# Re-ordering the closing layer norm's work, the score dots and the last groups' residual rows across the ACT, DVE and Pool streams

A Trainium2 kernel in raw Bass, reviewed for correctness before it was run.

## The reference

~~~python
import numpy as np
import jax
import jax.numpy as jnp
def _softmax(x, axis=-1):
    return jax.nn.softmax(x, axis=axis)
def _gelu(x):
    return jax.nn.gelu(x, approximate=True)
def _silu(x):
    return jax.nn.silu(x)
def _sigmoid(x):
    return jax.nn.sigmoid(x)
def _layernorm(x, axis=-1, eps=1e-05):
    m = jnp.mean(x, axis=axis, keepdims=True)
    v = jnp.var(x, axis=axis, keepdims=True)
    return (x - m) / jnp.sqrt(v + eps)
def _scatter_add(tgt, idx, src, axis=0):
    return tgt.at[idx].add(src)
def _segment_sum(src, seg, n):
    return jax.ops.segment_sum(src, seg, n)
kernel_name = 'mk_adj_resnorm_d2_adj_r2_dcb7cd'
def setup_inputs(seed: int=0):
    np.random.seed(seed)
    _w = jnp.asarray
    def _rec_inputs():
        import jax
        import jax.numpy as jnp
        _gk = jax.random.key(seed)
        x = 7.22e-05 + 1 * jax.random.normal(jax.random.fold_in(_gk, 1), (64, 128, 256), jnp.float32)
        _w = (1.0 + jnp.arange(128, dtype=jnp.float32)) ** (-0.5)
        _w = _w / _w.mean()
        _pij = jnp.clip(0.0625 * _w[:, None] * _w[None, :], 0.0, 1.0)
        _a = jax.random.uniform(jax.random.fold_in(_gk, 2), (64, 128, 128)) < _pij
        _a = jnp.logical_or(_a, jnp.eye(128, dtype=bool))
        _af = _a.astype(jnp.float32)
        _af = _af * jax.random.uniform(jax.random.fold_in(_gk, 3), (64, 128, 128), jnp.float32, 0.05, 1)
        adj = _af
        _nm = jnp.ones((64, 128), dtype=bool)
        nodemask = jnp.where(_nm, 1.0, 0.0).astype(jnp.float32)
        return (x, adj, nodemask)
    x, adj, nodemask = _rec_inputs()
    def _L0_gnn_setup():
        import jax, jax.numpy as jnp
        import numpy as np
        B, N, IN_DIM, ATT_DIM = (2, 4096, 256, 256)
        key = jax.random.key(seed)
        k1, k2, k3, k4 = jax.random.split(key, 4)
        X = jax.random.normal(k1, (B, N, IN_DIM), dtype=jnp.float32)
        adj = jax.random.uniform(k2, (B, N, N), dtype=jnp.float32)
        mask = jnp.ones((B, N), dtype=jnp.float32)
        Wqk = jax.random.normal(k3, (IN_DIM, 2 * ATT_DIM), dtype=jnp.float32) / np.sqrt(IN_DIM)
        Wv = jax.random.normal(k4, (IN_DIM, IN_DIM), dtype=jnp.float32) / np.sqrt(IN_DIM)
        return {'X': X, 'adj': adj, 'mask': mask, 'Wqk': Wqk, 'Wv': Wv}
    _L0_gnn_all = _L0_gnn_setup()
    _L0_gnn_in = {k: v for k, v in _L0_gnn_all.items() if k in ('Wqk', 'Wv')}
    del _L0_gnn_all
    def _L1_gnn_setup():
        import jax, jax.numpy as jnp
        import numpy as np
        EPS_LN = 1e-05
        def hypergraph_conv(x, adj, W, b):
            N, C, _ = adj.shape
            H = (adj != 0).astype(x.dtype)
            w = adj.reshape(N, -1)[:, :C]
            xw = jnp.einsum('ncd,hd->nch', x, W)
            Dn = jnp.einsum('nce,ne->nc', H, w)
            Dn = jnp.where(Dn > 0, 1.0 / Dn, 0.0)
            Be = H.sum(axis=1)
            Be = jnp.where(Be > 0, 1.0 / Be, 0.0)
            m = Be[:, :, None] * jnp.einsum('nce,nch->neh', H, xw)
            out = Dn[:, :, None] * jnp.einsum('nce,neh->nch', H, m)
            return out + b
        def layer_norm(x, g, b):
            mu = jnp.mean(x, axis=-1, keepdims=True)
            var = jnp.var(x, axis=-1, keepdims=True)
            return (x - mu) * jax.lax.rsqrt(var + EPS_LN) * g + b
        key = jax.random.key(seed)
        ks = jax.random.split(key, 4)
        N, C, Din, Dh, Dout = (16, 512, 256, 512, 256)
        x = jax.random.normal(ks[0], (N, C, Din), dtype=jnp.float32)
        adj = jax.random.uniform(ks[1], (N, C, C), dtype=jnp.float32, minval=0.1, maxval=1.0)
        W1 = jax.random.normal(ks[2], (Dh, Din), dtype=jnp.float32) * (1.0 / np.sqrt(Din))
        b1 = jnp.zeros((Dh,), dtype=jnp.float32)
        gamma = jnp.ones((Dh,), dtype=jnp.float32)
        beta = jnp.zeros((Dh,), dtype=jnp.float32)
        W2 = jax.random.normal(ks[3], (Dout, Dh), dtype=jnp.float32) * (1.0 / np.sqrt(Dh))
        b2 = jnp.zeros((Dout,), dtype=jnp.float32)
        return {'x': x, 'adj': adj, 'W1': W1, 'b1': b1, 'gamma': gamma, 'beta': beta, 'W2': W2, 'b2': b2}
    _L1_gnn_all = _L1_gnn_setup()
    _L1_gnn_in = {k: v for k, v in _L1_gnn_all.items() if k in ('W1', 'b1', 'gamma', 'beta', 'W2', 'b2')}
    del _L1_gnn_all
    return {'x': x, 'adj': adj, 'nodemask': nodemask, 'L0_gnn_Wqk': _L0_gnn_in['Wqk'], 'L0_gnn_Wv': _L0_gnn_in['Wv'], 'L1_gnn_W1': _L1_gnn_in['W1'], 'L1_gnn_b1': _L1_gnn_in['b1'], 'L1_gnn_gamma': _L1_gnn_in['gamma'], 'L1_gnn_beta': _L1_gnn_in['beta'], 'L1_gnn_W2': _L1_gnn_in['W2'], 'L1_gnn_b2': _L1_gnn_in['b2']}
def reference(x, adj, nodemask, L0_gnn_Wqk, L0_gnn_Wv, L1_gnn_W1, L1_gnn_b1, L1_gnn_gamma, L1_gnn_beta, L1_gnn_W2, L1_gnn_b2):
    import jax
    import jax.numpy as jnp
    def _L0_gnn_ref(X, adj, mask, Wqk, Wv):
        import jax, jax.numpy as jnp
        import numpy as np
        B, N, IN_DIM, ATT_DIM = (2, 4096, 256, 256)
        qk = X @ Wqk
        q, k = jnp.split(qk, 2, axis=-1)
        v = X @ Wv
        att_dim = q.shape[-1]
        inv_scale = 1.0 / jnp.sqrt(jnp.float32(att_dim))
        k_m = k * mask[:, :, None]
        agg = jnp.einsum('bij,bjd->bid', adj, k_m)
        w = inv_scale * mask * jnp.einsum('bid,bid->bi', q, agg)
        L = jax.nn.softmax(w, axis=1)[:, :, None] * v
        return L
    def _L1_gnn_ref(x, adj, W1, b1, gamma, beta, W2, b2):
        import jax, jax.numpy as jnp
        import numpy as np
        EPS_LN = 1e-05
        def hypergraph_conv(x, adj, W, b):
            N, C, _ = adj.shape
            H = (adj != 0).astype(x.dtype)
            w = adj.reshape(N, -1)[:, :C]
            xw = jnp.einsum('ncd,hd->nch', x, W)
            Dn = jnp.einsum('nce,ne->nc', H, w)
            Dn = jnp.where(Dn > 0, 1.0 / Dn, 0.0)
            Be = H.sum(axis=1)
            Be = jnp.where(Be > 0, 1.0 / Be, 0.0)
            m = Be[:, :, None] * jnp.einsum('nce,nch->neh', H, xw)
            out = Dn[:, :, None] * jnp.einsum('nce,neh->nch', H, m)
            return out + b
        def layer_norm(x, g, b):
            mu = jnp.mean(x, axis=-1, keepdims=True)
            var = jnp.var(x, axis=-1, keepdims=True)
            return (x - mu) * jax.lax.rsqrt(var + EPS_LN) * g + b
        h = jax.nn.relu(hypergraph_conv(x, adj, W1, b1))
        h = layer_norm(h, gamma, beta)
        y = hypergraph_conv(h, adj, W2, b2)
        return y + x
    x = _layernorm(x + _L0_gnn_ref(x, adj, nodemask, L0_gnn_Wqk, L0_gnn_Wv), axis=-1)
    x = _layernorm(x + _L1_gnn_ref(x, adj, L1_gnn_W1, L1_gnn_b1, L1_gnn_gamma, L1_gnn_beta, L1_gnn_W2, L1_gnn_b2), axis=-1)
    return x
_drawn_inputs = setup_inputs
def setup_inputs(seed=0):
    import zlib
    import numpy as np
    out = dict(_drawn_inputs(seed))
    spreads = {'L1_gnn_b1': (0.0, 0.1),
     'L1_gnn_gamma': (1.0, 0.2),
     'L1_gnn_beta': (0.0, 0.1),
     'L1_gnn_b2': (0.0, 0.1)}
    factors = {}
    for name, (base, spread) in spreads.items():
        noise = np.random.default_rng([zlib.crc32(name.encode()), seed]).standard_normal(out[name].shape)
        drawn = base * np.exp(spread * noise) if base else spread * noise
        out[name] = jnp.asarray(drawn.astype(out[name].dtype))
    for name, factor in factors.items():
        out[name] = (out[name] * factor).astype(out[name].dtype)
    return out
~~~

## The kernel before

This version passed the check below.

Parts that the change does not touch are left out, as marked.

~~~python
from contextlib import ExitStack
import concourse.bass as bass
from concourse import mybir
ALU = mybir.AluOpType
ACT = mybir.ActivationFunctionType
F32 = mybir.dt.float32
F32R = mybir.dt.float32r
BF16 = mybir.dt.bfloat16
AX_X = mybir.AxisListType.X
P = 128
EPS = 1e-5
class Group:
    def __init__(self, it, k):
        self.n = it * 2 + k
        self.half = it + k // 2
        self.par = k % 2
def wait(eng, sem, value):
    if isinstance(value, int) and value <= 0:
        return
    eng.wait_ge(sem, value)
def plain(eng, sem):
    eng.wait_ge(sem, 1)
def build_program(nc, x, adj, nodemask, Wqk, Wv, W1, b1, gamma, beta, W2, b2, out):
    B, N, D = x.shape
    DH = W1.shape[0]
    GR = 4
    NG = B // GR
    DC = D // P
    HC = DH // P
    GN = GR * N
    W2N = D + 2
    ALL = (0, 1, 2, 3)
    HALVES = ((0, 1), (2, 3))
    assert N == P and DC == 2 and HC == 4 and GN == 512 and NG % 2 == 0
    with ExitStack() as ctx:
        def sb(name, shape, dt=F32):
            return ctx.enter_context(nc.sbuf_tensor(name, shape, dt))
        def sem(name):
            return ctx.enter_context(nc.semaphore(name))
# ... lines 40 to 124 left out
        ps = ctx.enter_context(nc.psum_tensor("ps", [P, 8, 512], F32))
# ... lines 126 to 134 left out
        LAST_BANK = (0, 1, 2, 3)
# ... lines 136 to 153 left out
        M_LOADS = 3
        block = ctx.enter_context(nc.Block())
        @block.sync
        def _(sp):
            def load(g):
# ... lines 159 to 163 left out
                sp.dma_start(mrow_in[:, g.par], nodemask[rows]).then_inc(m_loaded[g.par], 16)
            def load_over(old, new):
                wait(sp, s["mv1_ready"], old.n + 1)
                wait(sp, s["am_ready"], old.n + 1)
                load(new)
            def store(g):
# ... lines 170 to 427 left out
            w1_transposes()
            pe.wait_ge(s["m_lo_ready"], 1)
            t_product(first)
            w2_transposes()
            s_product(first)
            p_transposes(first)
            pe.wait_ge(s["wv_lo_ready"], 1)
            v_product(first, (0,))
            w_transpose(first)
            v_product(first, (1, 2, 3))
            p_transpose(first)
            g_product(first)
            w2_mean()
            transpose_inputs(Group(0, 1))
            w2_beta()
            pe.wait_ge(s["cbeta_ready"], 1)
            pe.wait_ge(s["w2c_ready"], 1)
            step(Group(0, 0), Group(0, 1), Group(0, 2), None)
            step(Group(0, 1), Group(0, 2), Group(0, 3), Group(0, 0))
            with pe.Fori(1, NG // 2 - 1) as it:
                for k in range(2):
                    step(Group(it, k), Group(it, k + 1), Group(it, k + 2), Group(it - 1, k + 1))
            step(Group(0, NG - 2), Group(0, NG - 1), None, Group(0, NG - 3))
            end = Group(0, NG - 1)
            z_product(end)
            w1_product(end)
            c2_last(Group(0, NG - 2), ALL, end)
            w2_last(end)
            for ks in HALVES:
                c2_last(end, ks)
        @block.scalar
        def _(act):
            def zt_high(g):
                act.wait_ge(s["z_done"], g.n + 1)
                for c in range(DC):
                    nc.scalar.copy(zt_hi[:, c, :], ps_zt[:, c, :]).then_inc(s["zt_hi_ready"], 1)
            def t_copy(n):
                act.wait_ge(s["t_done"], n.n + 1)
                nc.scalar.copy(tt[:], ps_xt).then_inc(s["tt_ready"], 1)
            def hidden(g, by_block=False):
                for hc in range(HC):
                    act.wait_ge(s["w1_done"], g.n * HC + hc + 1)
                    if hc == 0:
                        wait(act, s["h_lo0_ready"], g.n)
                    if hc == 1:
                        wait(act, s["h_lo_ready"], g.n * (HC - 1))
                    nc.scalar.activation(h[:, hc, :], ps[:, W1_BANK[hc], :], ACT.Relu,
                                         bias=vec_cols[:, hc:hc + 1]).then_inc(s["h_ready"], 1)
                    act.wait_ge(s["h_ready"], g.n * HC + hc + 1)
                    nc.scalar.copy(h_hi[:, hc, :], h[:, hc, :]).then_inc(s["h_hi_ready"], 1)
                    if by_block:
                        if hc == 0:
                            act.wait_ge(s["q1_ready"], g.n)
                        nc.scalar.activation(sq[:, hc, :], h[:, hc, :], ACT.Square).then_inc(s["sq_ready"], 1)
                if not by_block:
                    wait(act, s["q1_ready"], g.n)
                    nc.scalar.activation(sq[:], h[:], ACT.Square).then_inc(s["sq_ready"], HC)
            def final_norm(g, ks=ALL):
                act.wait_ge(s["nmr_ready"], g.n * GR + ks[-1] + 1)
                if ks[0] == 0:
                    wait(act, stored[g.par], 16 * g.half)
                for k in ks:
                    nc.scalar.activation(y[:, g.par, k, :], f[:, k, :], ACT.Identity, bias=nmr[:, k:k + 1],
                                         scale=rstd2[:, k:k + 1]).then_inc(s["y_ready"], 1)
            def softmax_exp(n):
                act.wait_ge(s["wbias_ready"], n.n + 1)
                nc.scalar.activation(e_row[:], w_row[:], ACT.Exp, bias=w_bias[:], scale=1.0 / 16.0,
                                     accum_out=e_sum[:]).then_inc(s["e_ready"], 1)
            def u_copy(g, ks=ALL, bank=W2_BANK):
                for k in ks:
                    act.wait_ge(s["w2_done"], g.n * GR + k + 1)
                    if k == 0:
                        wait(act, s["u_ready"], g.n * GR)
                    nc.scalar.copy(u0[:, k, :], ps[:, bank[k], 0:W2N]).then_inc(s["u0_ready"], 1)
            def u_high(g):
                act.wait_ge(s["u_ready"], g.n * GR + GR)
                wait(act, s["c2_done"], g.n * GR)
                nc.scalar.copy(u_hi[:], u[:]).then_inc(s["u_hi_ready"], 1)
            def g_copy(n):
                act.wait_ge(s["g_done"], n.n + 1)
                wait(act, s["c2_done"], n.n * GR - GR)
                nc.scalar.copy(gp[:, n.par], ps_s).then_inc(s["gp_ready"], 1)
            def g_high(n):
                act.wait_ge(s["gp_ready"], n.n + 1)
                nc.scalar.copy(gp_hi[:, n.par], gp[:, n.par]).then_inc(s["gp_hi_ready"], 1)
            def xt_copy(m, parts=("xt", "high")):
                if "xt" in parts:
                    for c in range(DC):
                        act.wait_ge(s["xt_done"], m.n * DC + c + 1)
                        nc.scalar.copy(xt[:, c, :], ps_xt[:, c, :]).then_inc(s["xt_ready"], 1)
                if "high" in parts:
                    for c in range(DC):
                        act.wait_ge(s["xt_ready"], m.n * DC + c + 1)
                        nc.scalar.copy(xt_hi[:, c, :], xt[:, c, :]).then_inc(s["xt_hi_ready"], 1)
            def step(g, n, m, last, old):
                zt_high(g)
                t_copy(n)
                if last:
                    u_high(last)
                hidden(g)
                softmax_exp(n)
                if old:
                    final_norm(old)
                u_copy(g, (0,))
                g_copy(n)
                g_high(n)
                u_copy(g, (1, 2))
                if m:
                    xt_copy(m)
                u_copy(g, (3,))
            def w2_scaled():
                act.wait_ge(s["w2_tr"], 1)
                nc.scalar.copy(w2_t, ps[:, 6:8, :].rearrange("p a (b d) -> p (a b) d", d=D)).then_inc(
                    s["w2t_ready"], 1)
                act.wait_ge(s["vec_ready"], 1)
                for hc in range(HC):
                    off = (hc % 2) * D
                    ins = nc.scalar.activation(w2_g[:, hc, :], ps[:, 6 + hc // 2, off:off + D], ACT.Copy,
                                               scale=vec_cols[:, HC + hc:HC + hc + 1])
                ins.then_inc(s["w2g_ready"], 1)
            act.dma_start(wqk_raw[:], Wqk.rearrange("(c p) a -> p c a", p=P)).then_inc(s["wqk_loaded"], 16)
            act.dma_start(wv_raw[:], Wv.rearrange("(c p) a -> p c a", p=P)).then_inc(s["wv_loaded"], 16)
            first = Group(0, 0)
            xt_copy(first, ("xt",))
            act.wait_ge(s["wqk_tr"], 1)
            nc.scalar.copy(wq_t, ps[:, 4, :].rearrange("p (a d) -> p a d", a=DC)).then_inc(s["wqk_copied"], 1)
            xt_copy(first, ("high",))
            act.wait_ge(s["m_done"], 1)
            nc.scalar.copy(m_hi[:], ps[:, 6, :].rearrange("p (a d) -> p a d", a=DC)).then_inc(s["m_hi_ready"], 1)
            act.wait_ge(s["wv_loaded"], 16)
            nc.scalar.copy(wv_hi[:], wv_raw[:]).then_inc(s["wv_hi_ready"], 1)
            act.wait_ge(s["w1_tr"], 1)
            nc.scalar.copy(w1_hi[:], ps[:, 4:6, :]).then_inc(s["w1_hi_ready"], 1)
            t_copy(first)
            w2_scaled()
            softmax_exp(first)
            g_copy(first)
            g_high(first)
            xt_copy(Group(0, 1))
            act.wait_ge(s["w2beta_done"], 1)
            nc.scalar.copy(cbeta[:], ps[:, 5, 0:D]).then_inc(s["cbeta_ready"], 1)
            act.wait_ge(s["consts_ready"], 1)
            act.wait_ge(s["w2c_ready"], 1)
            nc.scalar.copy(w2_hi[:, :, 0:D], w2_c[:]).then_inc(s["w2_hi_ready"], 1)
            step(Group(0, 0), Group(0, 1), Group(0, 2), None, None)
            step(Group(0, 1), Group(0, 2), Group(0, 3), Group(0, 0), None)
            with act.Fori(1, NG // 2 - 1) as it:
                for k in range(2):
                    step(Group(it, k), Group(it, k + 1), Group(it, k + 2), Group(it - 1, k + 1), Group(it - 1, k))
            step(Group(0, NG - 2), Group(0, NG - 1), None, Group(0, NG - 3), Group(0, NG - 4))
            end = Group(0, NG - 1)
            zt_high(end)
            hidden(end, by_block=True)
            final_norm(Group(0, NG - 3))
            u_copy(end, ALL, LAST_BANK)
            final_norm(Group(0, NG - 2))
            final_norm(end, HALVES[0])
        @block.vector
        def _(dve):
            V = nc.vector
            def w1_low():
                dve.wait_ge(s["w1_hi_ready"], 1)
                V.tensor_tensor(w1_lo[:], ps[:, 4:6, :], w1_hi[:].bitcast(F32), ALU.subtract).then_inc(
                    s["w1_lo_ready"], 1)
            def w2_centred():
                dve.wait_ge(s["w2mean_done"], 1)
                dve.wait_ge(s["w2g_ready"], 1)
                V.tensor_tensor(w2_c[:], w2_g, ps[:, 4, 0:D].unsqueeze(1).to_broadcast([P, HC, D]),
                                ALU.subtract).then_inc(s["w2c_ready"], 1)
            def xt_low(m):
                for c in range(DC):
                    dve.wait_ge(s["xt_hi_ready"], m.n * DC + c + 1)
                    V.tensor_tensor(xt_lo[:, c, :], xt[:, c, :], xt_hi[:, c, :].bitcast(F32),
                                    ALU.subtract).then_inc(s["xt_lo_ready"], 1)
            def final_sum(g, ks=ALL):
                part = slice(ks[0], ks[-1] + 1)
                done = g.n * GR + ks[-1] + 1
                dve.wait_ge(s["c2_done"], done)
                dve.wait_ge(s["base_ready"], g.n + 1)
                if ks[0] == 0:
                    wait(dve, s["y_ready"], g.n * GR)
                V.tensor_tensor(f[:, part], ps_c2[:, part], base[:, part], ALU.add).then_inc(s["f_ready"], len(ks))
            def final_stats(g, ks=ALL):
                part = slice(ks[0], ks[-1] + 1)
                done = g.n * GR + ks[-1] + 1
                dve.wait_ge(s["f_ready"], done)
                for k in ks:
                    ins = V.bn_stats(st2[:, k, :], f[:, k, :])
                ins.then_inc(s["st2_ready"], len(ks))
                plain(dve, s["vec_ready"])
                dve.wait_ge(s["st2_ready"], done)
                for k in ks:
                    ins = V.bn_aggr(mv2[:, k, :], st2[:, k, :])
                ins.then_inc(s["mv2_ready"], len(ks))
                dve.wait_ge(s["mv2_ready"], done)
                V.tensor_scalar(ve2[:, part], mv2[:, part, 1], EPS, None, ALU.add).then_inc(s["ve2_ready"], len(ks))
            def final_bias(g, ks=ALL):
                part = slice(ks[0], ks[-1] + 1)
                dve.wait_ge(s["rstd2_ready"], g.n * GR + ks[-1] + 1)
                V.scalar_tensor_tensor(out=nmr[:, part], in0=mv2[:, part, 0], scalar=-1.0, in1=rstd2[:, part],
                                       op0=ALU.mult, op1=ALU.mult).then_inc(s["nmr_ready"], len(ks))
            def zt_low(g):
                for c in range(DC):
                    dve.wait_ge(s["zt_hi_ready"], g.n * DC + c + 1)
                    V.tensor_tensor(zt_lo[:, c, :], ps_zt[:, c, :], zt_hi[:, c, :].bitcast(F32),
                                    ALU.subtract).then_inc(s["zt_lo_ready"], 1)
            def incidence(m):
                dve.wait_ge(a_loaded[m.par], 16 * (m.half + 1))
                wait(dve, s["pn_ready"], m.n)
                wait(dve, s["ht_done"], m.n)
                V.tensor_scalar(hn[:], a_in[:, m.par], 0.0, None, ALU.not_equal).then_inc(s["hn_ready"], 1)
            def edge_sizes(n):
# ... lines 640 to 651 left out
                dve.wait_ge(s["deg_ready"], n.n + 1)
                V.scalar_tensor_tensor(out=deg1[:], in0=deg[:], scalar=0.0, in1=deg[:], op0=ALU.is_le,
                                       op1=ALU.max).then_inc(s["deg1_ready"], 1)
                dve.wait_ge(s["deg1_ready"], n.n + 1)
                V.reciprocal(deg_inv[:], deg1[:]).then_inc(s["dinv_ready"], 1)
                dve.wait_ge(s["dinv_ready"], n.n + 1)
                V.scalar_tensor_tensor(out=dn[:], in0=deg[:], scalar=0.0, in1=deg_inv[:], op0=ALU.is_gt,
                                       op1=ALU.mult).then_inc(s["dn_ready"], 1)
            def hidden_low(g, hc):
                dve.wait_ge(s["h_hi_ready"], g.n * HC + hc + 1)
                V.tensor_tensor(h_lo[:, hc, :], h[:, hc, :], h_hi[:, hc, :].bitcast(F32),
                                ALU.subtract).then_inc(s["h_lo_ready"], 1)
            def dots(n):
                dve.wait_ge(s["am_ready"], n.n + 1)
                dve.wait_ge(s["s_done"], n.n + 1)
                for k in range(GR):
                    V.tensor_tensor_reduce(dot_junk[:, k, :], ps_s[:, k, :], am[:, k, :], 1.0, 0.0, ALU.mult, ALU.add,
                                           w_col[:, k:k + 1]).then_inc(s["w_ready"], 1)
            def r_scale(n):
                dve.wait_ge(s["pt_done"], n.n + 1)
                dve.wait_ge(s["be_ready"], n.n + 1)
                V.tensor_tensor(rr[:], ps_pt, be[:].unsqueeze(2).to_broadcast([P, GR, N]),
                                ALU.mult).then_inc(s["rr_ready"], 1)
            def softmax_max(n):
                dve.wait_ge(s["wt_done"], n.n + 1)
                V.tensor_tensor(w_row[:], ps[0:GR, 2, 0:N], mrow_in[:, n.par], ALU.mult).then_inc(s["wrow_ready"], 1)
                dve.wait_ge(s["wrow_ready"], n.n + 1)
                V.tensor_reduce(w_max[:], w_row[:], AX_X, ALU.max).then_inc(s["wmax_ready"], 1)
                dve.wait_ge(s["wmax_ready"], n.n + 1)
                V.tensor_scalar(w_bias[:], w_max[:], -1.0 / 16.0, None, ALU.mult).then_inc(s["wbias_ready"], 1)
            def softmax_scale(n):
                dve.wait_ge(s["e_ready"], n.n + 1)
                V.reciprocal(e_inv[:], e_sum[:]).then_inc(s["einv_ready"], 1)
                dve.wait_ge(s["einv_ready"], n.n + 1)
                V.tensor_scalar(p_row[:], e_row[:], e_inv[:], None, ALU.mult).then_inc(s["prow_ready"], 1)
            def residual(n):
                dve.wait_ge(s["pcol_done"], n.n + 1)
                V.tensor_copy(p_col[:], ps[:, 2, N:N + GR]).then_inc(s["pcol_ready"], 1)
                dve.wait_ge(s["pcol_ready"], n.n + 1)
                for k in range(GR):
                    dve.wait_ge(s["v_done"], n.n * GR + k + 1)
                    V.scalar_tensor_tensor(out=r1[:, k, :], in0=ps_v[:, k, :], scalar=p_col[:, k:k + 1],
                                           in1=x_in[:, n.par, k, :], op0=ALU.mult,
                                           op1=ALU.add).then_inc(s["r1_ready"], 1)
            def x1_stats(n):
                for k in range(GR):
                    dve.wait_ge(s["r1_ready"], n.n * GR + k + 1)
                    V.bn_stats(st1[:, k, :], r1[:, k, :]).then_inc(s["st1_ready"], 1)
            def x1_aggregate(n):
                plain(dve, s["vec_ready"])
                dve.wait_ge(s["st1_ready"], n.n * GR + GR)
                for k in range(GR):
                    ins = V.bn_aggr(mv1[:, k, :], st1[:, k, :])
                ins.then_inc(s["mv1_ready"], 1)
                dve.wait_ge(s["mv1_ready"], n.n + 1)
                V.tensor_scalar(ve1[:], mv1[:, :, 1], EPS, None, ALU.add).then_inc(s["ve1_ready"], 1)
            def x1_apply(n):
                dve.wait_ge(s["rstd1_ready"], n.n + 1)
                wait(dve, s["base_ready"], n.n - 1)
                for k in range(GR):
                    V.tensor_scalar(x1[:, n.par, k, :], r1[:, k, :], mv1[:, k, 0:1], rstd1[:, k:k + 1],
                                    ALU.subtract, ALU.mult).then_inc(s["x1_ready"], 1)
            def square_sums(g, q_t):
                dve.wait_ge(s["qt_done"], g.n + 1)
                V.tensor_reduce(ssq[:], q_t, AX_X, ALU.add).then_inc(s["ssq_ready"], 1)
            def square_blocks(g, half):
                dve.wait_ge(s["sq_ready"], g.n * HC + 2 * half + 2)
                V.tensor_tensor(q1[:, half, :], sq[:, 2 * half, :], sq[:, 2 * half + 1, :], ALU.add).then_inc(
                    s["q1_ready"], 1)
                if half == 1:
                    dve.wait_ge(s["q1_ready"], g.n + 2)
                    V.tensor_tensor(q[:], q1[:, 0, :], q1[:, 1, :], ALU.add).then_inc(s["q_ready"], 1)
            def hidden_stats(g, ks=ALL):
                part = slice(ks[0], ks[-1] + 1)
                done = g.n * GR + ks[-1] + 1
                dve.wait_ge(s["u0_ready"], done)
                V.scalar_tensor_tensor(out=hmu2[:, part], in0=u0[:, part, D], scalar=-1.0, in1=u0[:, part, D],
                                       op0=ALU.mult, op1=ALU.mult).then_inc(s["hmu2_ready"], len(ks))
                dve.wait_ge(s["hmu2_ready"], done)
                V.scalar_tensor_tensor(out=hvar[:, part], in0=ssq[:, part], scalar=1.0 / DH, in1=hmu2[:, part],
                                       op0=ALU.mult, op1=ALU.add).then_inc(s["hvar_ready"], len(ks))
                dve.wait_ge(s["hvar_ready"], done)
                V.tensor_scalar(hve[:, part], hvar[:, part], 0.0, EPS, ALU.max, ALU.add).then_inc(
                    s["hve_ready"], len(ks))
            def u_rows(g, ks=ALL, before=None):
                dve.wait_ge(s["rs_ready"], g.n * GR + ks[-1] + 1)
                if before:
                    dve.wait_ge(s["c2_done"], before.n * GR + GR)
                elif ks[0] == 0:
                    wait(dve, s["u_lo_ready"], g.n)
                for k in ks:
                    V.scalar_tensor_tensor(out=u[:, k, :], in0=u0[:, k, 0:D], scalar=rs[:, k:k + 1], in1=cbeta[:],
                                           op0=ALU.mult, op1=ALU.add).then_inc(s["u_ready"], 1)
            def step(g, n, m, last, old):
                zt_low(g)
                if old:
                    final_sum(old)
                if last:
                    u_rows(last)
                degrees(n)
                edge_sizes(n)
                if old:
                    final_stats(old)
                hidden_low(g, 1)
                hidden_low(g, 2)
                dots(n)
                softmax_max(n)
                hidden_low(g, 3)
                r_scale(n)
                if old:
                    final_bias(old)
                softmax_scale(n)
                if m:
                    incidence(m)
                residual(n)
                x1_stats(n)
                x1_aggregate(n)
                x1_apply(n)
                if m:
                    xt_low(m)
                square_sums(g, ps_qt)
                hidden_stats(g)
            first = Group(0, 0)
            dve.wait_ge(s["wqk_tr"], 2)
            V.tensor_copy(wk_t, ps[:, 5, :].rearrange("p (a d) -> p a d", a=DC)).then_inc(s["wqk_copied"], 1)
            incidence(first)
            xt_low(first)
            edge_sizes(first)
            dve.wait_ge(s["m_hi_ready"], 1)
            V.tensor_tensor(m_lo[:], ps[:, 6, :].rearrange("p (a d) -> p a d", a=DC), m_hi[:].bitcast(F32),
                            ALU.subtract).then_inc(s["m_lo_ready"], 1)
            dve.wait_ge(s["vec_tr"], 1)
            V.tensor_copy(vec_cols[:], ps[:, 7, 0:3 * HC]).then_inc(s["vec_ready"], 1)
            degrees(first)
            w1_low()
            dots(first)
            softmax_max(first)
            r_scale(first)
            softmax_scale(first)
            incidence(Group(0, 1))
            residual(first)
            x1_stats(first)
            x1_aggregate(first)
            w2_centred()
            x1_apply(first)
            xt_low(Group(0, 1))
            dve.wait_ge(s["cbeta_ready"], 1)
            step(Group(0, 0), Group(0, 1), Group(0, 2), None, None)
            step(Group(0, 1), Group(0, 2), Group(0, 3), Group(0, 0), None)
            with dve.Fori(1, NG // 2 - 1) as it:
                for k in range(2):
                    step(Group(it, k), Group(it, k + 1), Group(it, k + 2), Group(it - 1, k + 1), Group(it - 1, k))
            step(Group(0, NG - 2), Group(0, NG - 1), None, Group(0, NG - 3), Group(0, NG - 4))
            end = Group(0, NG - 1)
            zt_low(end)
            final_sum(Group(0, NG - 3))
            u_rows(Group(0, NG - 2))
            final_stats(Group(0, NG - 3))
            hidden_low(end, 1)
            final_bias(Group(0, NG - 3))
            square_blocks(end, 0)
            hidden_low(end, 2)
            final_sum(Group(0, NG - 2))
            hidden_low(end, 3)
            square_blocks(end, 1)
            final_stats(Group(0, NG - 2))
            square_sums(end, ps[:, 4, :].rearrange("p (g n) -> p g n", g=GR))
            for ks in HALVES:
                hidden_stats(end, ks)
            final_bias(Group(0, NG - 2))
            for ks in HALVES:
                u_rows(end, ks, Group(0, NG - 2))
            for ks in HALVES:
                final_sum(end, ks)
                final_stats(end, ks)
            final_bias(end, HALVES[0])
            dve.wait_ge(s["rstd2_ready"], end.n * GR + GR)
            dve.wait_ge(stored[end.par], 16 * end.half)
            for k in HALVES[1]:
                V.tensor_scalar(y[:, end.par, k, :], f[:, k, :], mv2[:, k, 0:1], rstd2[:, k:k + 1], ALU.subtract,
                                ALU.mult).then_inc(s["y2_ready"], 1)
        @block.gpsimd
        def _(pool):
            Q = nc.gpsimd
            def setup():
                Q.memset(ident[:], 0.0).then_inc(s["ident_zero"], 1)
                pool.wait_ge(s["ident_zero"], 1)
                Q.affine_select(out=ident[:], in_=ident[:], compare_op=ALU.not_equal, fill=1.0, base=0,
                                pattern=[[-1, P]], channel_multiplier=1).then_inc(s["ident_ready"], 1)
                pool.wait_ge(s["ident_ready"], 1)
                Q.memset(ones[:], 1.0)
                Q.memset(neg_half[:], -0.5)
                Q.tensor_copy(ident_bf[:], ident[:]).then_inc(s["ones_ready"], 1)
                Q.memset(w2_hi[:, :, D:W2N].bitcast(F32), 1.0 / DH)
                Q.memset(w2_lo[:, :, D:W2N].bitcast(F32), 0.0)
                Q.memset(ones_mean[:], 1.0 / DH).then_inc(s["consts_ready"], 1)
            def weight_parts():
                pool.wait_ge(s["wv_hi_ready"], 1)
                Q.tensor_tensor(wv_lo[:], wv_raw[:], wv_hi[:].bitcast(F32), ALU.subtract).then_inc(s["wv_lo_ready"], 1)
                pool.wait_ge(s["vec_ready"], 1)
                Q.tensor_tensor(beta_rows, vec_cols[:, 2 * HC:3 * HC].unsqueeze(2).to_broadcast([P, HC, P]),
                                ones[:].unsqueeze(1).to_broadcast([P, HC, P]), ALU.mult).then_inc(s["beta_ready"], 1)
            def w2_low():
                pool.wait_ge(s["w2_hi_ready"], 1)
                Q.tensor_tensor(w2_lo[:, :, 0:D], w2_c[:], w2_hi[:, :, 0:D].bitcast(F32),
                                ALU.subtract).then_inc(s["w2_lo_ready"], 1)
            def masked_adj(n):
                pool.wait_ge(m_loaded[n.par], 16 * M_LOADS * (n.half + 1))
                wait(pool, s["w_ready"], n.n * GR)
                Q.tensor_tensor(am[:], a_in[:, n.par], mask_in[:, n.par], ALU.mult).then_inc(s["am_ready"], 1)
            def base_rows_0(g):
                pool.wait_ge(s["x1_ready"], g.n * GR + GR)
                Q.tensor_tensor(base0[:], x1[:, g.par], b2_rows[:].unsqueeze(1).to_broadcast([P, GR, D]),
                                ALU.add).then_inc(s["base0_ready"], 1)
            def base_rows(g):
                pool.wait_ge(s["base0_ready"], g.n + 1)
                wait(pool, s["f_ready"], g.n * GR)
                Q.tensor_tensor(base[:], base0[:], x1[:, g.par], ALU.add).then_inc(s["base_ready"], 1)
            def final_rstd(g, ks=ALL):
                part = slice(ks[0], ks[-1] + 1)
                pool.wait_ge(s["ve2_ready"], g.n * GR + ks[-1] + 1)
                if ks[0] == 0:
                    wait(pool, s["y_ready"], g.n * GR)
                Q.tensor_tensor(rstd2[:, part], ve2[:, part], neg_half[:, part], ALU.pow).then_inc(
                    s["rstd2_ready"], len(ks))
            def edge_weights(n):
                pool.wait_ge(m_loaded[n.par], 16 * M_LOADS * (n.half + 1))
                pool.wait_ge(s["hn_ready"], n.n + 1)
                wait(pool, s["deg_ready"], n.n)
                Q.tensor_tensor(he[:], hn[:], edge_in[:, n.par], ALU.mult).then_inc(s["he_ready"], 1)
            def scaled_incidence(n):
                pool.wait_ge(s["dn_ready"], n.n + 1)
                wait(pool, s["pt_done"], n.n)
                Q.tensor_tensor(pn[:], hn[:], dn[:].unsqueeze(2).to_broadcast([P, GR, N]),
                                ALU.mult).then_inc(s["pn_ready"], 1)
            def square_blocks(g):
                pool.wait_ge(s["sq_ready"], g.n * HC + HC)
                Q.tensor_tensor(q1[:], sq[:, 0:2, :], sq[:, 2:4, :], ALU.add).then_inc(s["q1_ready"], 1)
                pool.wait_ge(s["q1_ready"], g.n + 1)
                wait(pool, s["qt_done"], g.n)
                Q.tensor_tensor(q[:], q1[:, 0, :], q1[:, 1, :], ALU.add).then_inc(s["q_ready"], 1)
            def hidden_low_0(g):
                pool.wait_ge(s["h_hi_ready"], g.n * HC + 1)
                Q.tensor_tensor(h_lo[:, 0, :], h[:, 0, :], h_hi[:, 0, :].bitcast(F32),
                                ALU.subtract).then_inc(s["h_lo0_ready"], 1)
            def u_low(g):
                pool.wait_ge(s["u_hi_ready"], g.n + 1)
                Q.tensor_tensor(u_lo[:], u[:], u_hi[:].bitcast(F32), ALU.subtract).then_inc(s["u_lo_ready"], 1)
            def g_low(n):
                pool.wait_ge(s["gp_hi_ready"], n.n + 1)
                Q.tensor_tensor(gp_lo[:, n.par], gp[:, n.par], gp_hi[:, n.par].bitcast(F32),
                                ALU.subtract).then_inc(s["gp_lo_ready"], 1)
            def hidden_rstd(g, ks=ALL):
                part = slice(ks[0], ks[-1] + 1)
                pool.wait_ge(s["hve_ready"], g.n * GR + ks[-1] + 1)
                if ks[0] == 0:
                    wait(pool, s["u_ready"], g.n * GR)
                Q.tensor_tensor(rs[:, part], hve[:, part], neg_half[:, part], ALU.pow).then_inc(
                    s["rs_ready"], len(ks))
            def x1_rstd(n):
                pool.wait_ge(s["ve1_ready"], n.n + 1)
                Q.tensor_tensor(rstd1[:], ve1[:], neg_half[:], ALU.pow).then_inc(s["rstd1_ready"], 1)
            def step(g, n, last, old):
                edge_weights(n)
                masked_adj(n)
                if last:
                    u_low(last)
                scaled_incidence(n)
                hidden_low_0(g)
                if old:
                    final_rstd(old)
                if last:
                    base_rows_0(last)
                    base_rows(last)
                square_blocks(g)
                x1_rstd(n)
                g_low(n)
                hidden_rstd(g)
            setup()
            first = Group(0, 0)
            edge_weights(first)
            weight_parts()
            scaled_incidence(first)
            masked_adj(first)
            x1_rstd(first)
            g_low(first)
            w2_low()
            pool.wait_ge(s["b2_loaded"], 16)
            step(Group(0, 0), Group(0, 1), None, None)
            step(Group(0, 1), Group(0, 2), Group(0, 0), None)
            with pool.Fori(1, NG // 2 - 1) as it:
                for k in range(2):
                    step(Group(it, k), Group(it, k + 1), Group(it - 1, k + 1), Group(it - 1, k))
            step(Group(0, NG - 2), Group(0, NG - 1), Group(0, NG - 3), Group(0, NG - 4))
            end = Group(0, NG - 1)
            hidden_low_0(end)
            final_rstd(Group(0, NG - 3))
            base_rows_0(Group(0, NG - 2))
            base_rows(Group(0, NG - 2))
            final_rstd(Group(0, NG - 2))
            base_rows_0(end)
            for ks in HALVES:
                hidden_rstd(end, ks)
            base_rows(end)
            for ks in HALVES:
                final_rstd(end, ks)
_INS = ['x', 'adj', 'nodemask', 'L0_gnn_Wqk', 'L0_gnn_Wv', 'L1_gnn_W1', 'L1_gnn_b1', 'L1_gnn_gamma', 'L1_gnn_beta',
        'L1_gnn_W2', 'L1_gnn_b2']
def kernel(**inputs):
    import numpy as _np
    import concourse.bacc as _bacc
    from concourse import mybir as _mybir
    from concourse.bass_utils import run_bass_kernel_spmd as _run
    nc = _bacc.Bacc("TRN2", target_bir_lowering=False, num_devices=1)
    arrays, args = {}, []
    for name in _INS:
        a = _np.ascontiguousarray(inputs[name])
        arrays[f"in_{name}"] = a
        args.append(nc.dram_tensor(f"in_{name}", a.shape, _mybir.dt.from_np(a.dtype), kind="ExternalInput").ap())
    shape = inputs['x'].shape
    args.append(nc.dram_tensor("out_x", shape, _mybir.dt.float32, kind="ExternalOutput").ap())
    build_program(nc, *args)
    r = _run(nc, [arrays], core_ids=[0])
    return r.results[0]["out_x"]
~~~

## The change

The software pipeline keeps the final layer norm of group g-2 off the critical path of group g. ACT now runs `final_norm(old)` after all its PSUM copies. DVE runs `final_stats(old)` and `final_bias(old)` around `x1_apply(n)`, and Pool runs `final_rstd(old)` after `x1_rstd(n)`. `dots(n)` moves ahead of `hidden_low(g, 2)`, so the softmax chain starts sooner. In the epilogue the residual rows are built earlier and `final_sum(NG - 2)` yields to the last group's squares.

~~~diff
--- before.py
+++ after.py
@@ -525,17 +525,17 @@
                 if last:
                     u_high(last)
                 hidden(g)
                 softmax_exp(n)
-                if old:
-                    final_norm(old)
                 u_copy(g, (0,))
                 g_copy(n)
                 g_high(n)
                 u_copy(g, (1, 2))
                 if m:
                     xt_copy(m)
                 u_copy(g, (3,))
+                if old:
+                    final_norm(old)
             def w2_scaled():
                 act.wait_ge(s["w2_tr"], 1)
                 nc.scalar.copy(w2_t, ps[:, 6:8, :].rearrange("p a (b d) -> p (a b) d", d=D)).then_inc(
                     s["w2t_ready"], 1)
@@ -749,25 +749,25 @@
                 if last:
                     u_rows(last)
                 degrees(n)
                 edge_sizes(n)
-                if old:
-                    final_stats(old)
                 hidden_low(g, 1)
+                dots(n)
                 hidden_low(g, 2)
-                dots(n)
                 softmax_max(n)
                 hidden_low(g, 3)
                 r_scale(n)
-                if old:
-                    final_bias(old)
                 softmax_scale(n)
                 if m:
                     incidence(m)
                 residual(n)
                 x1_stats(n)
                 x1_aggregate(n)
+                if old:
+                    final_stats(old)
                 x1_apply(n)
+                if old:
+                    final_bias(old)
                 if m:
                     xt_low(m)
                 square_sums(g, ps_qt)
                 hidden_stats(g)
@@ -810,11 +810,11 @@
             hidden_low(end, 1)
             final_bias(Group(0, NG - 3))
             square_blocks(end, 0)
             hidden_low(end, 2)
-            final_sum(Group(0, NG - 2))
             hidden_low(end, 3)
             square_blocks(end, 1)
+            final_sum(Group(0, NG - 2))
             final_stats(Group(0, NG - 2))
             square_sums(end, ps[:, 4, :].rearrange("p (g n) -> p g n", g=GR))
             for ks in HALVES:
                 hidden_stats(end, ks)
@@ -917,15 +917,15 @@
                 if last:
                     u_low(last)
                 scaled_incidence(n)
                 hidden_low_0(g)
-                if old:
-                    final_rstd(old)
                 if last:
                     base_rows_0(last)
                     base_rows(last)
                 square_blocks(g)
                 x1_rstd(n)
+                if old:
+                    final_rstd(old)
                 g_low(n)
                 hidden_rstd(g)
             setup()
             first = Group(0, 0)
@@ -943,17 +943,17 @@
                 for k in range(2):
                     step(Group(it, k), Group(it, k + 1), Group(it - 1, k + 1), Group(it - 1, k))
             step(Group(0, NG - 2), Group(0, NG - 1), Group(0, NG - 3), Group(0, NG - 4))
             end = Group(0, NG - 1)
+            base_rows_0(Group(0, NG - 2))
             hidden_low_0(end)
+            base_rows(Group(0, NG - 2))
             final_rstd(Group(0, NG - 3))
-            base_rows_0(Group(0, NG - 2))
-            base_rows(Group(0, NG - 2))
+            base_rows_0(end)
+            base_rows(end)
             final_rstd(Group(0, NG - 2))
-            base_rows_0(end)
             for ks in HALVES:
                 hidden_rstd(end, ks)
-            base_rows(end)
             for ks in HALVES:
                 final_rstd(end, ks)
 _INS = ['x', 'adj', 'nodemask', 'L0_gnn_Wqk', 'L0_gnn_Wv', 'L1_gnn_W1', 'L1_gnn_b1', 'L1_gnn_gamma', 'L1_gnn_beta',
         'L1_gnn_W2', 'L1_gnn_b2']
~~~

## The check

The check is the build for the chip, then a run in the instruction-level simulator with its race detector on. The run must end, and the outputs must be finite and agree with the reference within bounds. The ways it can end:

A. it passes
B. a data race: two accesses to the same memory (SBUF, PSUM or DRAM) that nothing orders, a PSUM bank conflict among them
C. a semaphore race: a wait that different increments can meet, or an increment or clear that is not ordered with a wait and can change what the wait sees
D. deadlock or hang: instructions wait on each other for ever, whether the build finds the cycle, the simulator stops, or the run times out
E. NaN or inf turns up in an output or on the way
F. wrong values: finite, but they differ from the reference by more than the check allows
G. a read of memory that was never written or still holds another tile's data, or an access out of bounds
H. the build refuses the kernel: no space, an operand or instruction that the hardware rules do not allow, or a check of the builder such as low-precision accumulation
I. the chip stops the program with an error

## The review, before the run

There are 64/4 = 16 groups, so NG = 16 and `end.n` = 15. No semaphore, wait value, shape or arithmetic changes; only the order within ACT, DVE and Pool does. The risks are a new wait cycle, or an ordering that used to follow from the old order.

**Steady-state cycle check.** In step g, `final_norm(old)` needs `nmr_ready`, so DVE must reach `final_bias(old)`.
- DVE's chain is `x1_aggregate(n)`, `final_stats(old)`, `x1_apply(n)`, `final_bias(old)`.
- Pool's chain is `base_rows(last)`, `square_blocks(g)`, `x1_rstd(n)`, `final_rstd(old)`.
- `x1_apply` waits `base_ready` >= n.n-1 = g, which is `base_rows(g-1)`. That waits `f_ready` >= 4(g-1), met by `final_sum(g-2)` early in the same DVE step.
- `final_rstd(old)` needs `ve2_ready`, produced before `x1_apply`.
- `hidden_stats(g)` needs all `u0_ready`, and `u_copy(g, (3,))` precedes the moved `final_norm`.

No cycle closes here.

**f, nmr, rstd2, ve2, mv2.** `final_sum` for group j waits `y_ready` >= 4j, so `final_norm(j-1)` has finished with f, nmr and rstd2. `final_rstd` carries the same wait. Later production of y only delays these; both waits remain explicit.

**y and the stores.** `wait(act, stored[g.par], 16 * g.half)` still guards y. The SP order is not shown. A deadlock would need the store of g-2 queued ahead of the load of g+2, since `incidence(m)` now precedes `final_bias(old)`. That load becomes legal at `mv1_ready` in step g-1, before the store was ready even in the old order, so such a queue is unlikely.

**dots before hidden_low 2.** `dots(n)` needs `am_ready` and `s_done`. It hangs only if PE consumes `h_lo[2]` before `s_product(n)`. PE's step is not shown. `tt` is ready before `hidden(g)`, and the `u_copy` order suggests W2 products run by row block after the score work. Reading `ps_s` earlier cannot hurt a later PE write there.

**Epilogue, base.** `base_rows(end)` waits `f_ready` >= 60, which `final_sum(14)` supplies. That needs `c2_done` >= 60, `base_ready` >= 15 and `y_ready` >= 56.
- The last is `final_norm(13)`, needing `final_rstd(13)`, which Pool issues before `base_rows(end)`.
- `base_rows(14)` needs `f_ready` >= 56, from DVE's early `final_sum(13)`.
- Nothing on that path needs `final_rstd(14)` or `hidden_rstd(end)`, now behind it.

So there is no hang, and base is not overwritten before it is read.

**Epilogue, base0.** This place deserves the least trust. Pool now runs `base_rows(14)`, `final_rstd(13)`, `base_rows_0(end)`. Formerly `final_rstd(14)` stood between, and its `ve2_ready` implied that `base_rows(14)` had completed. Now `ve2_ready` for group 13 implies only `base_rows(13)`.

The write of base0 after its read is therefore held by Pool order alone. Both are elementwise over identical partitions, and the Trainium skill's "GPSIMD Engine Reference" gives each core its own 16 partitions, starting the next instruction after its share of the last. A later write cannot pass that earlier read. The read-after-write keeps its `base0_ready` wait. The earlier `base_rows_0(14)` is ordered against `base_rows(13)`: `x1_apply(end)` waits `base_ready` >= 14, and DVE then raises `hve_ready`, on which Pool waits.

**Epilogue PSUM.** `final_sum(14)` now follows `hidden_low(end, 3)` and `square_blocks(end, 1)`, so `h_lo_ready` and `q_ready` no longer imply the C2 banks were read. `LAST_BANK` is 0..3 and the square transpose uses bank 4. `ps_c2` is defined out of view. Banks 0..3 look like those idled by the missing next groups, with C2 above bank 4. `u_rows(end)` still follows `final_sum(14)`, so the next C2 write is ordered.

**Other points.** `q1_ready` still reaches 15 from Pool, then 16 and 17 from DVE. Loads still wait `mv1_ready` and `am_ready`, and every DVE read of the loaded buffers precedes that increment. Numerics are identical.

A 0.74, B 0.13, C 0.02, D 0.07, E 0.005, F 0.015, G 0.01, H 0.005, I 0.005
Forecast: A

## The result

The version failed with a data race.

~~~text
RaceCondition: Single-core race (core 0)
WRITE(base0) without proper synchronization with prior op READ(base0) which is Pool instruction #214, but this WRITE is only synchronized with Pool instructions through #212.
Prior Instruction I-3068 :  PL TensorTensor wait:S[f_ready]>=56 out=[dt.float32@base_set:[[1024, 128], [1, 1024]]] in=[dt.float32@base0_set:[[1024, 128], [1, 1024]], dt.float32@x1_set:[[2048, 128], [1, 1024]]] op=AluOpType.add  update:S[base_ready]++1
Current Instruction I-3073 :  PL TensorTensor wait:S[x1_ready]>=64 out=[dt.float32@base0_set:[[1024, 128], [1, 1024]]] in=[dt.float32@x1_set+1024:[[2048, 128], [1, 1024]], dt.float32@b2_rows_set:[[256, 128], [0, 4], [1, 256]]] op=AluOpType.add  update:S[base0_ready]++1
~~~

## The repair

A later version passed the same check. Against the failing version:

~~~diff
--- before.py
+++ after.py
@@ -855,18 +855,19 @@
                 pool.wait_ge(s["w2_hi_ready"], 1)
                 Q.tensor_tensor(w2_lo[:, :, 0:D], w2_c[:], w2_hi[:, :, 0:D].bitcast(F32),
                                 ALU.subtract).then_inc(s["w2_lo_ready"], 1)
             def masked_adj(n):
                 pool.wait_ge(m_loaded[n.par], 16 * M_LOADS * (n.half + 1))
                 wait(pool, s["w_ready"], n.n * GR)
                 Q.tensor_tensor(am[:], a_in[:, n.par], mask_in[:, n.par], ALU.mult).then_inc(s["am_ready"], 1)
             def base_rows_0(g):
                 pool.wait_ge(s["x1_ready"], g.n * GR + GR)
+                wait(pool, s["base_ready"], g.n)
                 Q.tensor_tensor(base0[:], x1[:, g.par], b2_rows[:].unsqueeze(1).to_broadcast([P, GR, D]),
                                 ALU.add).then_inc(s["base0_ready"], 1)
             def base_rows(g):
                 pool.wait_ge(s["base0_ready"], g.n + 1)
                 wait(pool, s["f_ready"], g.n * GR)
                 Q.tensor_tensor(base[:], base0[:], x1[:, g.par], ALU.add).then_inc(s["base_ready"], 1)
             def final_rstd(g, ks=ALL):
                 part = slice(ks[0], ks[-1] + 1)
                 pool.wait_ge(s["ve2_ready"], g.n * GR + ks[-1] + 1)
~~~

## Why

The fault is in the Pool epilogue. With NG = 16, `Group(0, NG - 2)` is group 14 and `end` is group 15. The new order is `base_rows_0(14)`, `hidden_low_0(end)`, `base_rows(14)`, `final_rstd(13)`, `base_rows_0(end)`, `base_rows(end)`, `final_rstd(14)`.

`base0` is a single buffer. `base_rows(14)` reads it, and `base_rows_0(end)` writes it again two calls later. The message names this pair. The read is the add that waits `S[f_ready]>=56` (14 * 4) and updates `base_ready`. The write is the add that waits `S[x1_ready]>=64` (15 * 4 + 4) and updates `base0_ready`.

The buffer is free once the read has completed, which `base_ready` reaching 15 signals. Every wait that Pool passes between the two falls short of proving that.
- `final_rstd(13)` waits `ve2_ready` >= 56. `final_stats(13)` raises that after `final_sum(13)`, which waits `base_ready` >= 14. This proves `base_rows(13)`.
- The same call waits `y_ready` >= 52, which concerns an older group.
- `base_rows_0(end)` waits `x1_ready` >= 64, raised by `x1_apply(end)`. That function's `wait(dve, s["base_ready"], n.n - 1)` asks for 14, so it also proves only `base_rows(13)`.

In the old order `final_rstd(14)` stood between the read and the write. It waits `ve2_ready` >= 60, which `final_stats(14)` raises after `final_sum(14)`, and `final_sum(14)` waits `base_ready` >= 15. That chain ordered the write by accident of position. Moving `base_rows_0(end)` above `final_rstd(Group(0, NG - 2))` cut it.

Both instructions are on Pool, and the detector still reports the write as "only synchronized with Pool instructions through #212", while the read is #214. Issue order on the same engine therefore did not count as order for this pair.

The repair is one line in `base_rows_0`: `wait(pool, s["base_ready"], g.n)`. For `end` it asks for 15, and in the printed code only `base_rows` increments `base_ready`, so the write now follows completion of the read. It is a real dependency on the reader's own semaphore and no mere change of the report. It adds no deadlock: the awaited `base_rows` comes earlier in Pool's own order, and for group 0 the helper skips the wait.

Inside the loop the line makes explicit what already held. There, `hidden_rstd(g)` waits `hve_ready`, raised after `x1_apply(g + 1)`, which waits `base_ready` >= g; that covers `base_rows(g - 1)` before the next step's `base_rows_0(g)`.

The other moves have nothing to do with the fault: `final_norm(old)` on ACT, `dots`, `final_stats` and `final_bias` on DVE, `final_rstd(old)` in Pool's step, and the later `final_sum(NG - 2)`. The repaired version keeps them all and passes.

The evidence does not show whether any value would have come out wrong, since only the race report is printed.

## On a chip

Probably only the checker objects. Both instructions are elementwise over the same 128 partitions, and the Trainium skill's "GPSIMD Engine Reference" says each core serves its own 16 partitions and goes on to the next instruction after finishing its share, so the hazard it measured, reading what a different core wrote, does not arise here. No measurement of a write after a read on one core is shown, so harm is not excluded.

## The review in hindsight

The review found the exact pair and the cause, and then closed it: "The write of base0 after its read is therefore held by Pool order alone." From there it argued "A later write cannot pass that earlier read" and forecast A, with 0.13 on B. The numbers before that step were right, including that `ve2_ready` for group 13 implies only `base_rows(13)`.

The unchecked assumption was that an argument about how the cores proceed would satisfy a race detector. The check accepts semaphore order, and the review had just concluded that none held this pair.

The code gave warning. Pool waits on its own results in `pool.wait_ge(s["ident_zero"], 1)`, `pool.wait_ge(s["q1_ready"], g.n + 1)` and `pool.wait_ge(s["base0_ready"], g.n + 1)`, so Pool's order was not being relied on there. For `base_rows_0(14)` the review itself traced a chain through `hve_ready`. Held to that same standard, `base_rows_0(end)` fails.

Nothing printed contradicts its other findings: the version that adds only the missing wait passes with every other move in place.

## What to carry to other kernels

When instructions on one engine are reordered, list every buffer that the engine both reads and rewrites, and for each rewrite find the semaphore value that proves the earlier read complete. A wait that stood between the two by chance may have been the only proof, and moving it or moving past it removes the order although no wait value changed. If the chain ends in "the same queue", count the order as unproven, since this race detector refused it here, and check whether a wait on the reader's own completion semaphore, as in the repair, can be added without a deadlock.
